# A change to a kernel

A Trainium2 kernel in raw Bass. Each change is traced through the code before it is run; then its result is given, and at the end why.

## The inputs

From the reference program:

~~~python
kernel_name = 'mk_decoder_postln_d1_seqx_r4_f1f54d'
~~~

The reference program's inputs, by name, type and shape:

~~~text
x: float32 [2, 512, 1024]
ctx_4096: float32 [2, 1024, 1024]
L0_attn_qkv_w: float32 [12288, 1024]
L0_attn_out_w: float32 [1024, 4096]
L0_attn_gate_w: float32 [4096, 1024]
L0_attn_norm_w: float32 [4096]
L0_xattn_x1_scale: float32 [1]
L0_xattn_x1_zp: float32 [1]
L0_xattn_x2_scale: float32 [1]
L0_xattn_x2_zp: float32 [1]
L0_ffn_up: float32 [16, 64, 256]
L0_ffn_down: float32 [16, 256, 64]
L0_ffn_perm: int32 [1024]
~~~

## The kernel

This version passes the check below. Parts that the changes do not touch are left out, as marked.

~~~python
# ... lines 1 to 6 stand in the diff
I32 = mybir.dt.int32
ALU = mybir.AluOpType
ACT = mybir.ActivationFunctionType
P = 128
B, S, D = 2, 512, 1024
KT = D // P
ST = S // P
H, HD = 32, 128
GH = 2
NG = H // GH
HT = S // 2
CTX = 1024
FH, FD, FM = 16, 64, 256
FP = FH * FD // P
HALF = 512
W_SCALE = 64.0
# ... lines 23 to 27 left out
LAYER_IDX, N_LAYERS = 1, 32
NSTAGE = 5
NH = 8
F_SCALE = 16.0
NX = 6
QT = KT // 2
# ... lines 34 to 36 left out
G_BLOCK = {0: 0, 2: 1, 3: 2, 1: 3}
# ... lines 38 to 47 left out
STAGGER = (1, 1)
# ... lines 49 to 57 stand in the diff
     "acc", "ctx_scaled", "ctx_clamped", "row_mm", "row", "norm_mm", "norm_var", "norm_eps", "norm_rstd",
     "resid", "stats", "aggr", "var_eps", "rstd", "shift", "normed", "q1_scaled", "q1_clamped", "q1_n", "q1_tmm",
# ... lines 60 to 67 stand in the diff
    + [f"gathered{b}_{p}" for b in range(B) for p in range(FP)]
)
HELD = ("held", 0)
# ... lines 71 to 77 stand in the diff
BESIDE_KV = {
    "p1": "a0 s2",
# ... lines 80 to 94 left out
        self.slots, self.free_at, self.at = list(slots), free_at, 0
    def take(self):
        assert any(self.free_at[slot] is not HELD for slot in self.slots)
        while self.free_at[self.slots[self.at]] is HELD:
            self.at = (self.at + 1) % len(self.slots)
        slot, self.at = self.slots[self.at], (self.at + 1) % len(self.slots)
        token, self.free_at[slot] = self.free_at[slot], HELD
        return slot, slot, token
    def give(self, slot, token):
        self.free_at[slot] = token
    def join(self, other):
        self.slots += other.slots
class Plan:
    def __init__(self):
        self.steps, self.value = [], {}
        self.bank_free = [None] * 8
        self.ring, self.main_ring, self.aring = (Ring(r, self.bank_free) for r in (range(3), range(3, 7), range(7, 8)))
# ... lines 112 to 122 left out
        self.sig_at, self.sig_free = 0, [None, None]
# ... lines 124 to 130 stand in the diff
        self.ssq_done, self.acc_done = ("ones_set", 1), {}
        self.ctx_done, self.stash = [None, None], None
        self.row_done, self.row_free = [None, None], [None, None]
        self.q1n_free, self.q1t_free = {}, {}
        self.x2_stored, self.x2_over = [[], []], [None, None]
        self.h_free, self.h_at = [None] * NH, 0
# ... lines 137 to 140 left out
    def tick(self, name, by=1):
        self.value[name] = self.value.get(name, 0) + by
        return name, self.value[name]
    def add(self, kind, **fields):
        fields["kind"] = kind
        self.steps.append(fields)
        return fields
    def load(self, b, s):
        i, slot, free = self.raw.take()
# ... lines 150 to 163 left out
        _, b, i = item["what"]
# ... lines 165 to 173 left out
        slot = self.loads % 2
# ... lines 175 to 177 left out
        self.unsplit.append(dict(what=what, slot=slot, landed=landed))
# ... lines 179 to 190 left out
        lo = self.tick("w_lo")
# ... lines 192 to 202 left out
        lo = self.tick("w_lo")
# ... lines 204 to 219 left out
        lo = self.tick("w_lo")
# ... lines 221 to 227 left out
        block, x, bank = PRODUCTS[i]
        free = {1: self.bank_free[0], 7: self.bank_free[2], 2: self.t_seeded, 6: self.t_seeded, 5: self.t_u3,
                4: self.t_u3, 3: self.t_c22}[i]
# ... lines 231 to 233 left out
        mm = self.t_mm[i] = self.tick("prod_mm")
# ... lines 235 to 252 left out
        place, sign = ((0, 1.0), (1, 1.0), (2, -1.0), (None, -1.0))[r]
# ... lines 254 to 259 left out
    def gate_out(self, r):
        done, place, sign = self.result(r)
# ... lines 262 to 264 left out
    def silu(self, done, place, sign, dst, dst_free):
        st = self.add("silu", done=done, place=place, sign=sign, silu=self.tick("silu"),
                      dst=dst, free=dst_free if isinstance(dst_free, list) else [dst_free], slot=self.late_slot,
                      hi=self.tick("qkv_hi"))
        return st["silu"], self.tick("qkv_lo")
    def qk_out(self, which, r):
# ... lines 271 to 302 stand in the diff
        self.release(place, lo)
        self.qk_done[("k", r // 2, b)] = lo
        self.add("v_turn_late", b=b, r=r, slot=self.late_slot, ready=lo, free=max(self.v_hl_free))
        turned = self.tick(f"v_late{b}", 32)
        if r == 1:
            self.v_done[b] = [[turned]] * GH
    def v_out(self, r):
        done, place, sign = self.result(r)
        silu, lo = self.silu(done, place, sign, ("v_unit", r), self.s_free if r == 2 else self.vo_free)
        self.release(place, lo)
        self.add("v_turn", r=r, ready=lo, free=max(self.v_hl_free))
        self.v_turned[r] = self.tick(f"v_turned{r}", 16)
        if r == 2:
# ... lines 316 to 322 stand in the diff
    def part_v(self, v, part):
# ... lines 324 to 326 left out
        before = (v["free"][0], v["free"][1], v.get("copied"), v.get("sub"))[part]
        mm = self.tick("v_mm")
# ... lines 329 to 340 left out
    def end_v(self, v, half):
# ... lines 342 to 348 stand in the diff
        self.part_v(v, 0)
# ... lines 350 to 354 left out
    def scores(self, n, unit, whole=False):
# ... lines 356 to 362 stand in the diff
            self.s_ready = self.tick("s_lo")
            self.main_ring.give(bank, self.s_ready)
            st["parts"].append(part)
        self.qk_free = self.scores_mm[unit] = part["mm"]
        self.decay_free[h % 2] = part["decayed"]
    def attend(self, n, unit, whole=False):
        h, b = n * GH + unit // 2, unit % 2
        i, bank, free = self.aring.take()
        gi = self.sig_at % 2
        self.sig_at += 1
        st = self.add("attend", h=h, b=b, bank=bank, free=free, s=self.s_ready, v=self.v_done[b][h % GH], gi=gi,
                      mm=self.tick("attend_mm"), sq_free=self.sig_free[gi], sq=self.tick("sq"), ssq_before=self.ssq_done,
                      whole=whole)
        if not whole:
            j, st["bank2"], st["free2"] = self.main_ring.take()
            st["state"], st["rate"] = self.st_done[h % GH], self.rate_ready[h % GH]
            st["inter_mm"], st["inter"], st["joined"] = self.tick("inter_mm"), self.tick("inter"), self.tick("joined")
            self.main_ring.give(j, st["inter"])
            self.rate_free[h % GH] = st["inter"]
            self.q_read = st["mm"]
        self.s_free = st["mm"]
        self.v_hl_free[b] = st["mm"]
        self.ssq_done = self.sig_free[gi] = self.tick("ssq")
        self.attended = dict(bank=bank, i=i, sq=st["sq"])
# ... lines 387 to 390 left out
    def gated(self, n, unit):
        h, b, bank = n * GH + unit // 2, unit % 2, self.attended["bank"]
        blocked = n < N_BLOCKED
        self.add("gated", h=h, b=b, bank=bank, sq=self.attended["sq"], gate=self.gate_done[h % GH], unit=unit,
                 blocked=blocked, free=[self.scores_mm[1 if unit < 2 else 3]] if blocked else [])
        done = self.gate_free[h % GH] = self.g_unit[unit] = self.tick("gated")
        if not blocked:
            done = self.split_block(G_BLOCK[unit], ("bank", bank), done)
        self.aring.give(self.attended["i"], done)
# ... lines 400 to 402 left out
        after = {S3: [self.g_unit[0], self.g_unit[1], self.g_done.get(0)], S2: [self.g_unit.get(3), self.g_done.get(S3)],
                 S1: [self.g_unit.get(3), self.g_summed], S4: [self.g_done.get(1), self.g_summed]}[block]
# ... lines 405 to 407 left out
        self.split_block(block, ("unit", {S3: 0, S2: 0, S1: 1, S4: 2}[block]), self.g_sums[block])
    def out_stage(self, n, s, stage):
        if stage == 0:
            taken = [self.main_ring.take() for _ in range(3)]
            self.out_at = dict(ring=[t[0] for t in taken], banks=[t[1] for t in taken], free=[t[2] for t in taken], read={})
        at = self.out_at
        free, read = at["free"], at["read"]
        before = {1: free[0], 7: free[2], 2: read.get("seed"), 6: read.get("seed"), 5: read.get("u2"), 4: read.get("p7"),
# ... lines 416 to 421 left out
        st = self.add("out_stage", n=n, s=s, stage=stage, products=products, banks=at["banks"], seed_free=free[1], adds=[])
        if stage == 0:
            read["seed"] = self.tick("out_seeded")
        def add(place, b, half, mm):
            key = (b, s, half)
            st["adds"].append(dict(place=place, b=b, half=half, mm=mm, before=self.acc_done.get(key)))
            self.acc_done[key] = self.tick("acc")
            return self.acc_done[key]
# ... lines 430 to 440 left out
    def out(self, n, b, s, half):
        i, bank, free = self.main_ring.take()
        st = self.add("out", n=n, b=b, s=s, half=half, bank=bank, free=free, w=self.vo_ready[1] if n < NG - 1 else self.late_ready,
                      gated=max(self.g_done[G_BLOCK[i * B + b]] for i in range(GH)), mm=self.tick("out_mm"),
                      before=self.acc_done.get((b, s, half)))
        self.acc_done[(b, s, half)] = self.tick("acc")
        self.main_ring.give(bank, self.acc_done[(b, s, half)])
        for i in range(GH):
            self.g_free[G_BLOCK[i * B + b]] = st["mm"]
        if n < NG - 1:
# ... lines 451 to 457 stand in the diff
            self.add("rate", h=n * GH + g, what=what, free=self.rate_free[g])
            self.rate_ready[g] = self.tick(f"rate_in{g}", 16)
# ... lines 460 to 463 left out
        st = self.add("context_row", b=b, ready=self.ctx_done[b], row_free=self.row_free[b], parts=[])
        for _ in range(2):
# ... lines 466 to 474 left out
        st = self.add("normalise", b=b, s=s, rstd=("rstd", self.steps_rstd(b, s)), shift=self.tick("shift"))
# ... lines 476 to 479 left out
        i, bank, free = self.ring.take()
        st = self.add("row_scale", b=b, s=s, bank=bank, free=free, ssq=self.ssq_done, mm=self.tick("norm_mm"),
                      var=self.tick("norm_var"))
# ... lines 483 to 486 left out
        st = self.add("residual", b=b, s=s, slot=j, rs=rs, landed=landed, acc=max(self.acc_done[(b, s, i)] for i in range(2)))
        done = self.tick("resid")
# ... lines 489 to 491 left out
        j, slot, free = self.raw.take()
        st = self.add("quantise", b=b, s=s, slot=slot, free=free, x=x1, scaled=self.tick("q1_scaled"),
                      clamped=self.tick("q1_clamped"), dst_free=self.q1n_free[(b, s % 2)])
# ... lines 495 to 497 left out
        i, bank, free = self.ring.take()
        st = self.add("q1_transpose", b=b, s=s, bank=bank, free=free, q1n=q1n, mm=self.tick("q1_tmm"),
                      dst_free=self.q1t_free[(b, s % 2)])
# ... lines 501 to 506 left out
        i, bank, free = self.ring.take()
        st = self.add("row_sum", b=b, s=s, bank=bank, free=free, q1t=q1t, ctx=self.ctx_done[b],
                      mm=self.tick("rsum_mm"), rsum=self.tick("rsum"), row=self.row_done[b])
        self.ring.give(i, st["rsum"])
        rowed = self.tick("rowed")
        st = self.add("ctx_product", b=b, s=s, rowed=rowed, parts=[])
        for _ in range(2):
# ... lines 514 to 521 left out
        j, slot, free = self.raw.take()
        st = self.add("x2_store", b=b, s=s, slot=slot, free=free, x2=x2, parts=[])
        for _ in range(2):
# ... lines 525 to 534 left out
        to_sum, to_add, begun, totals, done = [], [], [], [], []
# ... lines 536 to 622 left out
        st = self.add("last_stats", b=b, banks=[t[1] for t in totals], sum1=done[0], sum2=done[1], mean=self.tick("mean"),
                      spread=[self.tick("mean_spread") for _ in range(ST)], mean2=self.tick("mean2"),
                      var=self.tick("var"), var_c=self.tick("var_c"))
# ... lines 626 to 649 left out
def product_pair(plan, kind, n, slots, order=(1, 7, 2, 6, 5, 4, 3), b=None, put_off=()):
# ... lines 651 to 677 left out
def main_part(plan):
# ... lines 679 to 749 left out
    for n in range(1, NG):
        last, stashing = n == NG - 1, n <= B * KT // 2
        def score(i):
            return lambda: plan.scores(n - 1, UNITS[i])
        def attend(i):
            return lambda: plan.attend(n - 1, UNITS[i])
        def gated(i):
            return lambda: plan.gated(n - 1, UNITS[i])
        def stages(*steps):
            return [lambda step=step: plan.out_stage(n - 1, step // 4, step % 4) for step in steps]
        def out(*js):
            return [lambda j=j: plan.out(n - 1, j // 8, j // 2 % 4, j % 2) for j in js]
        def part(i):
            return lambda: split_pair(i)
        def gate(r):
# ... lines 765 to 771 stand in the diff
            return lambda: plan.turn_keys(g)
        def units(i):
            return [lambda: plan.split_unit(i)] if blocked else []
# ... lines 775 to 777 left out
            return [lambda: plan.split_sum(block)] if blocked else []
# ... lines 779 to 787 stand in the diff
        })
# ... lines 789 to 811 left out
        product_pair(plan, "k", n, {
            "p1": stages(4) + stages(5) + ([stash] if stashing else []),
# ... lines 814 to 822 stand in the diff
            "p1": stages(12) + [turn(1), part(1)],
            "p7": stages(13) + [part(2)],
# ... lines 825 to 833 left out
    plan.late_units_free = plan.pair_slot_free[late]
# ... lines 835 to 838 left out
    plan.first_mm = dict(plan.t_mm)
# ... lines 840 to 842 left out
    for slot in range(NSTAGE):
        plan.raw.free_at[slot] = plan.tmp_free if slot == 4 else plan.pair_slot_free[slot // 2]
# ... lines 845 to 847 left out
    plan.ring = plan.main_ring
# ... lines 849 to 868 left out
        free = [max(plan.v_hl_free), ("rowed", plan.value["rowed"])]
        plan.h_free[:] = [free] * 4 + [[plan.g_free[i]] for i in range(4)]
        plan.sum_free[1] = [plan.q1n_free[(0, 0)], plan.q1n_free[(0, 1)]]
# ... lines 872 to 875 left out
        plan.ring = plan.main_ring = Ring(range(7), plan.bank_free)
# ... lines 877 to 894 left out
    plan = Plan()
# ... lines 896 to 898 left out
class Chip:
    def __init__(self, nc, stack, dram):
        def sb(name, shape, dt):
            return stack.enter_context(nc.sbuf_tensor(name, shape, dt))
        self.dram = dram
        self.sem = {n: stack.enter_context(nc.semaphore(n)) for n in SEMAPHORES}
# ... lines 905 to 910 left out
        self.units = {name: sb(f"{name}_units", [P, GH, 2, B, S], F16) for name in ("q", "k")}
        self.gates = sb("gate_units", [P, GH, B, S], F32)
        self.sig32 = [sb(f"sig32_{i}", [P, S], F32) for i in range(2)]
        self.s7 = sb("p7_copy", [P, S], F32)
        self.s_kt = sb("scores_keys", [P, 7 * S], F16)
        self.v_hl = sb("v_split", [P, 2, 2, B, 2, GH, HD], F16)
        self.g = sb("gated_split", [P, 7, 2, S], F16)
        self.decay_sb = [sb(f"decay_sb{i}", [P, S], F32) for i in range(2)]
        self.ssq = sb("ssq", [P, B, S], F32)
        self.nw_sb = sb("norm_w_sb", [P, H], F32)
        self.ident32 = sb("ident32", [P, P], F32)
# ... lines 922 to 931 stand in the diff
        self.stats = late[:, 3 * P:3 * P + 12].rearrange("p (h k) -> p h k", h=2)
# ... lines 933 to 970 left out
        self.banks = [stack.enter_context(nc.psum_tensor(f"bank{i}", [P, HALF], F32)) for i in range(8)]
# ... lines 972 to 990 left out
        src = self.sums_pair[:, :] if part == 2 else self.raw_pair[:, slot, blocks]
# ... lines 992 to 998 left out
        src = self.sums_pair[:, :] if part == 2 else self.raw_pair[:, slot, blocks]
# ... lines 1000 to 1003 left out
        src = self.raw_pair[:, slot, 2 * part:2 * part + 2].rearrange("p c m -> p (c m)")
# ... lines 1005 to 1017 left out
        first, last = slice(0, QT), slice(QT, KT)
# ... lines 1019 to 1022 left out
    def placed(self, place):
        return self.s7[:, :] if place is None else self.banks[place][:, :]
    def split_targets(self, st):
        dst = st["dst"]
        if dst[0] == "kv":
            _, b, r = dst
# ... lines 1029 to 1032 left out
    def split_target(self, dst):
        if dst[0] == "v":
            return [self.v_hl[:, dst[2], n, dst[1]].rearrange("p i g d -> p (i g d)") for n in range(2)]
        if dst[0] == "v_unit":
            return [self.v_units[dst[1]][:, n * S:(n + 1) * S] for n in range(2)]
# ... lines 1038 to 1046 stand in the diff
        return self.small[:, st["b"] * ST + st["s"]]
# ... lines 1048 to 1054 stand in the diff
    if token is not None:
        engine.wait_ge(sem[token[0]], token[1])
def sync_program(sp, c, plan):
    sem = c.sem
    for st in plan.steps:
        kind = st["kind"]
        if kind == "load":
            until(sp, sem, st["free"])
            sp.dma_start(c.raw[st["slot"]][:, :], c.dram["x_n"][st["b"], st["s"]]).then_inc(sem[f"raw_in{st['slot']}"], 16)
        elif kind == "ffn_load":
            until(sp, sem, st["free"])
            sp.dma_start({"up": c.up_sb, "down": c.down_sb}[st["name"]], c.dram[st["name"]]).then_inc(sem["ffn_in"], 16)
        elif kind == "decay":
            slot = st["h"] % 2
            for token in st["free"]:
                until(sp, sem, token)
            sp.dma_start(c.decay_sb[slot][:, 0:st["width"]], c.dram["decay"][st["h"]][:, 0:st["width"]]
                         ).then_inc(sem[f"decay_in{slot}"], 16)
# ... lines 1073 to 1085 stand in the diff
            sp.dma_start(c.raw_pair[:, slot].rearrange("p (h c) m -> p h (c m)", h=GH),
                         c.pair_source(st["what"])).then_inc(sem[f"pair_in{slot}"], 16)
        elif kind == "v_turn":
            r = st["r"]
            sp.wait_ge(sem["qkv_lo"], st["ready"][1])
            until(sp, sem, st["free"])
            sp.dma_start(c.v_hl[:, r % 2, :, :, :, 1 - r // 2].rearrange("p n b i d -> p (n b i) d"),
                         c.v_units[r], transpose=True).then_inc(sem[f"v_turned{r}"], 16)
        elif kind == "v_turn_late":
            b, r = st["b"], st["r"]
            sp.wait_ge(sem["qkv_lo"], st["ready"][1])
            until(sp, sem, st["free"])
# ... lines 1098 to 1104 left out
                         c.stash_of(st["slot"])[1]).then_inc(sem["stash_out"], 16)
        elif kind == "ctx_load":
            b, i = st["b"], st["i"]
            until(sp, sem, st["free"])
# ... lines 1109 to 1116 left out
def three(pe, out, pairs, fresh=True):
    n = 3 * len(pairs)
    m = 0
    for (a_hi, a_lo), (b_hi, b_lo) in pairs:
        for a, b in ((a_hi, b_hi), (a_hi, b_lo), (a_lo, b_hi)):
            m += 1
            last = pe.matmul(out, a, b, start=fresh and m == 1, stop=m == n, skip_group_check=not fresh)
    return last
def tensor_program(pe, c, plan):
    sem = c.sem
    for st in plan.steps:
# ... lines 1128 to 1137 left out
            until(pe, sem, st["free"])
# ... lines 1139 to 1155 left out
            until(pe, sem, st["before"])
# ... lines 1157 to 1181 left out
        elif kind == "attend":
# ... lines 1183 to 1185 left out
            for token in st["v"]:
                until(pe, sem, token)
            whole, (_, s_hl, off) = st["whole"], c.scores_of(st)
# ... lines 1189 to 1201 stand in the diff
                pe.matmul(bank[:, to], vh, sl, start=False, stop=False)
# ... lines 1203 to 1217 stand in the diff
            until(pe, sem, st["free"])
            pe.wait_ge(sem["w_lo"], st["w"][1])
            pe.wait_ge(sem["g_lo"], st["gated"][1])
# ... lines 1221 to 1224 left out
        elif kind == "out_stage":
            cols = slice(st["s"] * P, (st["s"] + 1) * P)
            for p in st["products"]:
                block, w, place = OUT_PRODUCTS[p["i"]]
                out, fresh, last = c.banks[st["banks"][place]][:, :], p["i"] in (1, 7), p["i"] in (2, 3, 4)
                until(pe, sem, p["before"])
# ... lines 1231 to 1346 left out
def scalar_program(act, c, plan):
# ... lines 1348 to 1351 left out
    for st in plan.steps:
# ... lines 1353 to 1400 left out
        elif kind == "scores":
            groups, s_hl, off = c.scores_of(st)
            for group, part in zip(groups, st["parts"]):
                width, at = sum(width_of(j, st["whole"]) for j in group), off[group[0]]
                act.wait_ge(sem["decayed"], part["decayed"][1])
                until(act, sem, st["s_free"])
                act.activation(s_hl[:, 0, at:at + width], c.banks[part["bank"]][:, 0:width], ACT.Copy,
                               scale=1.0).then_inc(sem["s_hi"])
        elif kind == "attend":
# ... lines 1410 to 1412 left out
            if not st["whole"]:
                act.wait_ge(sem["joined"], st["joined"][1])
            act.activation(c.sig32[st["gi"]][:, :], bank[:, :], ACT.Square).then_inc(sem["sq"])
# ... lines 1416 to 1425 stand in the diff
            until(act, sem, st["free"])
            act.activation(c.g[:, st["block"], 0], c.g_source(st["src"]), ACT.Copy, scale=G_SCALE).then_inc(sem["g_hi"])
        elif kind == "out_stage":
            if st["stage"] == 0:
                act.wait_ge(sem["out_mm"], st["products"][0]["mm"][1])
                until(act, sem, st["seed_free"])
                act.activation(c.banks[st["banks"][1]][:, :], c.banks[st["banks"][0]][:, :], ACT.Copy).then_inc(sem["out_seeded"])
        elif kind == "wo_split":
            src, (hi, _) = c.wo_blocks(st["part"], st["slot"])
            for token in st["free"]:
                until(act, sem, token)
            act.wait_ge(sem[st["ready"][0]], st["ready"][1])
            act.activation(hi, src, ACT.Copy, scale=W_SCALE).then_inc(sem["w_hi"])
# ... lines 1439 to 1488 left out
def vector_program(dve, c, plan):
    sem = c.sem
    dve.memset(c.ssq[:, :, :], 0.0).then_inc(sem["ones_set"])
    def split_low(src, scale, hi, lo):
        return dve.scalar_tensor_tensor(out=lo, in0=src, scalar=scale, in1=hi, op0=ALU.mult, op1=ALU.subtract)
    for st in plan.steps:
# ... lines 1495 to 1568 left out
        elif kind == "quant_consts":
# ... lines 1570 to 1579 left out
            dve.tensor_tensor(c.kc, c.c1s, c.c2, ALU.mult).then_inc(sem["norm_eps"])
            dve.wait_ge(sem["norm_eps"], 3)
            dve.tensor_scalar(c.kc, c.kc, float(CTX), None, ALU.mult).then_inc(sem["quant_set"])
            dve.wait_ge(sem["quant_set"], 1)
        elif kind == "scores":
            slot = st["h"] % 2
            dve.wait_ge(sem[f"decay_in{slot}"], st["decay"][1])
            groups, s_hl, off = c.scores_of(st)
            for turn in range(len(groups) + 1):
                if turn < len(groups):
                    part, width = st["parts"][turn], 0
                    dve.wait_ge(sem["score_mm"], part["mm"][1])
                    if st["whole"]:
                        for j in groups[turn]:
                            n = S - P * j
                            ps = c.banks[part["bank"]][:, width:width + n]
                            ins = dve.tensor_tensor(ps, ps, c.decay_sb[slot][:, 0:n], ALU.mult)
# ... lines 1597 to 1604 stand in the diff
                    width, at = sum(width_of(j, st["whole"]) for j in group), off[group[0]]
                    dve.wait_ge(sem["s_hi"], part["hi"][1])
# ... lines 1607 to 1632 stand in the diff
        elif kind == "gated":
# ... lines 1634 to 1638 left out
            for token in st["free"]:
                until(dve, sem, token)
            dve.scalar_tensor_tensor(out=c.g32[st["unit"]] if st["blocked"] else bank[:, :], in0=bank[:, :],
                                     scalar=c.nw_sb[:, h:h + 1], in1=c.gate_at(st), op0=ALU.mult,
                                     op1=ALU.mult).then_inc(sem["gated"])
        elif kind == "g_split":
            hi, lo = (c.g[:, st["block"], i] for i in range(2))
            dve.wait_ge(sem["g_hi"], st["hi"][1])
            split_low(c.g_source(st["src"]), G_SCALE, hi, lo).then_inc(sem["g_lo"])
# ... lines 1648 to 1840 left out
def kernel(x, ctx_4096, L0_attn_qkv_w, L0_attn_out_w, L0_attn_gate_w, L0_attn_norm_w, L0_xattn_x1_scale,
# ... lines 1842 to 1845 left out
    def rows(a):
        return np.ascontiguousarray(a)
    x = np.asarray(x)
    xf = x.reshape(B * S, D)
    qkv = np.asarray(L0_attn_qkv_w).reshape(H, 3, HD, KT, P)
# ... lines 1851 to 1858 stand in the diff
        "w_qk": rows(qkv[:, 0:2].transpose(0, 1, 4, 3, 2).reshape(H, 2, P, KT * HD)),
        "w_v": rows(qkv[:, 2].reshape(NG, GH, HD, KT, P)[[0, NG - 1]].transpose(0, 4, 3, 1, 2).reshape(2, P, KT * GH * HD)),
        "w_vt": rows(qkv[:, 2].reshape(NG, GH, HD, KT, P)[:, ::-1].transpose(0, 1, 4, 3, 2).reshape(H, P, KT * HD)),
        "w_gate": rows(np.asarray(L0_attn_gate_w).reshape(H, HD, KT, P).transpose(0, 3, 2, 1).reshape(H, P, KT * HD)),
# ... lines 1863 to 1869 stand in the diff
            L0_xattn_x1_scale, L0_xattn_x1_zp, L0_xattn_x2_scale, L0_xattn_x2_zp)])[None, :], (P, 4))),
# ... lines 1871 to 1875 left out
    dram = {n: nc.dram_tensor(n, a.shape, mybir.dt.from_np(a.dtype), kind="ExternalInput").ap() for n, a in data.items()}
    dram["out"] = [nc.dram_tensor(f"out_t{b}", (D, S), F32, kind="ExternalOutput").ap() for b in range(B)]
    dram["ctx16"] = [nc.dram_tensor(f"ctx16_{b}", (P, KT * D), BF16, kind="Internal").ap() for b in range(B)]
    dram["scratch"] = [nc.dram_tensor(f"x2_t{b}", (D, S), F32, kind="Internal").ap() for b in range(B)]
# ... lines 1880 to 1882 left out
~~~

## The check

Each version is built for the chip and then run in the instruction-level simulator with its race detector on. The run must end, and the outputs must be finite and agree with the reference within bounds. A version can fail by a data race, a semaphore race, a deadlock, NaN or inf, wrong values, a read of memory that it has not written, or a refusal by the build. The simulator fills memory that was never written with NaN and refuses most reads of bytes that still belong to an earlier tile.

## Change 1, to the kernel above

~~~diff
--- before.py
+++ after.py
@@ -1,6 +1,7 @@
 import concourse.bass as bass
 from concourse import mybir
 from contextlib import ExitStack
+import math
 F32 = mybir.dt.float32
 F16 = mybir.dt.float16
 BF16 = mybir.dt.bfloat16
@@ -49,9 +50,11 @@
 SCORE_GROUPS = ((0,), (1, 3), (2,))
 S_OFF = {0: 0, 1: S, 3: 2 * S - P, 2: 2 * S}
 N_SCORES = sum(S - P * j for j in range(ST))
-HALF_GROUPS = ((0, 2), (1, 3))
-H_OFF = {0: 0, 2: HT, 1: 2 * HT, 3: 2 * HT + P}
-N_HALF = 2 * (HT + P)
+NC = ST
+CHUNK_GROUPS = ((0, 1, 2, 3),)
+C_OFF = {j: j * P for j in range(ST)}
+SLOPES = [(2.0 ** (-8.0 / H * (h + 1.0))) * (1.0 - LAYER_IDX / (N_LAYERS - 1 + 1e-5) + 1e-5) for h in range(H)]
+CARRY = [math.exp(-P * slope) for slope in SLOPES]
 SEMAPHORES = (
     ["const_in", "ones_set", "constants", "quant_set", "x_hi", "x_lo", "w_hi", "w_lo", "silu", "qkv_hi", "qkv_lo",
      "gate_sig", "score_mm", "decayed", "s_hi", "s_lo", "attend_mm", "sq", "gated", "g_sum", "g_hi", "g_lo", "ssq", "out_mm", "out_seeded",
@@ -60,8 +63,8 @@
      "q1_t", "rsum_mm", "rsum", "rowed", "x_mm", "x_acc", "t_mm", "t_copy", "ffn_in", "f_hi", "f_lo", "up_mm", "gelu", "down_mm", "y", "sum_act", "sum1", "sum2", "sq_last", "total_mm", "mean", "mean_spread", "mean_mm", "mean2", "var", "var_c",
      "rs", "rs_spread", "rs_mm", "y_sub", "y_mul", "stored", "bits_set", "x_t1", "x_t3", "x_t2", "x_t4", "pair_sum",
      "prod_mm", "seeded", "p7_copied", "u3", "c22", "v_mm", "v_copied", "v_sub",
-     "k_rate", "kd_hi", "kd_lo", "state_mm", "st_hi", "st_lo", "inter_mm", "inter", "joined"]
-    + [f"k_turned{h}" for h in range(GH)] + [f"rate_in{i}" for i in range(2)]
+     "k_rate", "kd_hi", "kd_lo", "state_mm", "carry", "carried", "st_hi", "st_lo", "inter_mm", "inter", "joined"]
+    + [f"k_turned{r}" for r in range(GH * 2)] + [f"rate_in{i}" for i in range(2)]
     + ["stashed", "stash_out"] + [f"ctx_in{b}" for b in range(B)] + [f"pair_in{i}" for i in range(2)] + [f"v_turned{r}" for r in range(GH * 2)] + [f"v_late{b}" for b in range(B)] + [f"xm_in{i}" for i in range(4)]
     + [f"raw_in{i}" for i in range(NSTAGE)] + [f"raw_out{i}" for i in range(NSTAGE)]
     + [f"decay_in{i}" for i in range(2)]
@@ -71,7 +74,7 @@
 FIRST = {
     "before": "x0 v0 t1 v1 l x2 p00 t3 p10 x1 p11 p01 x3 w0 t2 p02 w2 p12 x5 p03",
     "q": {"p1": "x4 x6 w1 e00", "p7": "l", "p6": "w0 w1 p13", "p5": "w2", "p4": "l", "p3": "w0"},
-    "k": {"p1": "e10", "p6": "w1 w2 l d0", "p5": "j0", "p3": "d1 c w0 j1"},
+    "k": {"p1": "e10", "p6": "w1 w2 l d0", "p5": "j0 d3", "p4": "j3 d2", "p3": "j2 d1 c w0 j1"},
     "gate": {"p2": "e01 e11", "p6": "s0", "p5": "g0", "p4": "w1 w2", "p3": "l g2 g3 g1"},
 }
 BEFORE_KV = "n8 n9 n11 n13 s0 n10"
@@ -124,7 +127,8 @@
         self.decay_ready, self.decay_free = {}, [None, None]
         self.v_done, self.v_hl_free, self.v_turned = [None, None], [None, None], [None] * GH * 2
         self.s_ready, self.s_free = None, None
-        self.q_read, self.kd, self.k_turned, self.st_done = None, {}, [None] * GH, [None] * GH
+        self.q_read, self.kd, self.k_turned, self.st_done = None, {}, [None] * GH * 2, [None] * GH
+        self.late_kd_free = None
         self.rate_ready, self.rate_free = [None, None], [None, None]
         self.g_done, self.g_free, self.g_split, self.scores_mm = {}, [None] * 7, None, {}
         self.g_unit, self.g_sums, self.g_summed = {}, {}, None
@@ -271,32 +275,41 @@
         done, place, sign = self.result(r)
         silu, lo = self.silu(done, place, sign, (which, r), [self.qk_free, self.g_split] if which == "k" else
                              [self.qk_free, self.q_read])
-        if which == "k" and r % 2 == 0:
-            self.kd[r // 2] = place, silu
+        if which == "k":
+            self.kd[r] = place, silu
         else:
             self.release(place, lo)
         for b in range(B):
             self.qk_done[(which, r // 2, b)] = lo
-    def decay_keys(self, g):
-        place, silu = self.kd[g]
+    def decay_keys(self, r):
+        place, silu = self.kd[r]
         gi = self.sig_at % 2
         self.sig_at += 1
-        self.add("k_decay", g=g, gi=gi, place=place, silu=silu, sig_free=self.sig_free[gi], rate=self.rate_ready[g])
-        rate = self.rate_free[g] = self.sig_free[gi] = self.tick("k_rate")
+        self.add("k_decay", r=r, gi=gi, place=place, silu=silu, sig_free=self.sig_free[gi], rate=self.rate_ready[r // 2])
+        rate = self.rate_free[r // 2] = self.sig_free[gi] = self.tick("k_rate")
         self.release(place, rate)
-        self.kd[g] = gi, rate
-    def turn_keys(self, g):
-        gi, rate = self.kd[g]
-        self.add("k_turn", g=g, gi=gi, rate=rate, free=self.s_free, hi=self.tick("kd_hi"), before=self.q_read)
+        self.kd[r] = gi, rate
+    def turn_keys(self, r):
+        gi, rate = self.kd[r]
+        free = self.late_kd_free if r % 2 else self.s_free
+        self.add("k_turn", r=r, gi=gi, rate=rate, free=free, hi=self.tick("kd_hi"), before=self.q_read)
         lo = self.sig_free[gi] = self.tick("kd_lo")
         self.steps[-1]["lo"] = lo
-        self.s_free = self.k_turned[g] = self.tick(f"k_turned{g}", 16)
-    def state(self, g):
-        i, bank, free = self.main_ring.take()
-        self.add("state", g=g, bank=bank, free=free, turned=self.k_turned[g], v=self.v_first[g],
-                 mm=self.tick("state_mm"), hi=self.tick("st_hi"))
-        self.st_done[g] = self.tick("st_lo")
+        self.k_turned[r] = self.tick(f"k_turned{r}", 16)
+        if r % 2:
+            self.late_kd_free = self.k_turned[r]
+        else:
+            self.s_free = self.k_turned[r]
+    def state(self, n, g):
+        (i, bank, free), (i2, bank2, free2) = self.main_ring.take(), self.main_ring.take()
+        gi = self.sig_at % 2
+        self.sig_at += 1
+        self.add("state", h=n * GH + g, g=g, gi=gi, sig_free=self.sig_free[gi], carry=self.tick("carry"), bank=bank, free=free, bank2=bank2, free2=free2,
+                 turned=self.k_turned[2 * g:2 * g + 2], v=self.v_first[g], v2=self.v_second[g], mm=self.tick("state_mm"),
+                 mm2=self.tick("state_mm"), second=self.tick("carried"), third=self.tick("carried"), hi=self.tick("st_hi"))
+        self.st_done[g] = self.sig_free[gi] = self.tick("st_lo")
         self.main_ring.give(i, self.st_done[g])
+        self.main_ring.give(i2, self.st_done[g])
     def kv_out(self, b, r):
         done, place, sign = self.result(r)
         silu, lo = self.silu(done, place, sign, ("kv", b, r), [self.qk_free, self.g_split, self.late_units_free])
@@ -316,7 +329,8 @@
             self.s_free = self.v_turned[r]
         if r == 1:
             self.v_done = [[self.v_turned[2:], self.v_turned[:2]] for _ in range(B)]
-            self.v_first = [[self.v_turned[2]], [self.v_turned[0]]]
+            self.v_first = [self.v_turned[2], self.v_turned[0]]
+            self.v_second = [self.v_turned[3], self.v_turned[1]]
     def begin_v(self, b):
         (_, bank0, free0), (_, bank1, free1) = self.main_ring.take(), self.main_ring.take()
         return dict(b=b, banks=(bank0, bank1), free=(free0, free1), mm=[None, None])
@@ -342,7 +356,7 @@
         bank = v["banks"][half]
         silu, done = self.silu(v["mm"][half], bank, 1.0, ("v", v["b"], half), self.v_hl_free[v["b"]])
         self.v_done[v["b"]] = [[done]] * GH
-        self.v_first = [[done]] * GH
+        self.v_first = self.v_second = [done] * GH
         self.main_ring.give(bank, done)
     def values(self, b):
         v = self.begin_v(b)
@@ -356,7 +370,7 @@
         h, b = n * GH + unit // 2, unit % 2
         st = self.add("scores", h=h, b=b, qk=max(self.qk_done[(name, unit // 2, b)] for name in ("q", "k")),
                       s_free=self.s_free, decay=self.decay_ready[h % 2], parts=[], whole=whole)
-        for _ in (SCORE_GROUPS if whole else HALF_GROUPS):
+        for _ in (SCORE_GROUPS if whole else CHUNK_GROUPS):
             i, bank, free = self.main_ring.take()
             part = dict(bank=bank, free=free, mm=self.tick("score_mm"), decayed=self.tick("decayed"),
                         hi=self.tick("s_hi"))
@@ -451,7 +465,7 @@
             self.vo_free = st["mm"]
     def load_decay(self, h, whole=False):
         slot = h % 2
-        self.add("decay", h=h, free=[self.decay_free[slot]] + ([self.rate_free[slot]] if whole else []), width=S if whole else HT)
+        self.add("decay", h=h, free=[self.decay_free[slot]] + ([self.rate_free[slot], self.q_read] if whole else []), width=S if whole else P)
         self.decay_ready[slot] = self.tick(f"decay_in{slot}", 16)
     def load_rates(self, n, what):
         for g in range(GH):
@@ -765,7 +779,7 @@
             return lambda: plan.gate_out(r)
         blocked = n <= N_BLOCKED
         def state(g):
-            return lambda: plan.state(g)
+            return lambda: plan.state(n - 1, g)
         def decay(g):
             return lambda: plan.decay_keys(g)
         def turn(g):
@@ -779,9 +793,10 @@
         def wo(part):
             return lambda: split_vo(part)
         product_pair(plan, "gate", n, {
-            "p1": [state(0), part(0), part(1)] + [part(2), wo_sum],
-            "p7": [attend(0), score(1), gated(0)],
-            "p6": units(0) + [attend(1), gated(1), score(2), state(1)],
+            "p1": [part(0), part(1)] + [part(2), wo_sum],
+            "p7": [state(0)],
+            "p2": [attend(0), score(1), gated(0)],
+            "p6": units(0) + [state(1), attend(1), gated(1), score(2)],
             "p5": [wo(0)],
             "p4": sums(S3) + [gate(0), attend(2), score(3), gated(2)] + split_sum(S3) + [wo(1)],
             "p3": [gate(1), wo(2)] + units(2),
@@ -814,9 +829,9 @@
             "p7": stages(6),
             "p2": stages(7),
             "p6": [part(0)] + stages(8) + [decay(0), part(1)] + stages(9),
-            "p5": stages(10) + [part(2)] + [turn(0)],
-            "p4": [decay(1)] + stages(11),
-            "p3": [part(0)],
+            "p5": stages(10) + [part(2)] + [turn(0), decay(3)],
+            "p4": [turn(3), decay(2)] + stages(11),
+            "p3": [part(0), turn(2), decay(1)],
         })
         plan.load_rates(n, "q")
         product_pair(plan, "v", n, {
@@ -922,10 +937,12 @@
         self.perm_sb = sb("perm_sb", [P, KT], I32)
         self.quant_sb = sb("quant_sb", [P, 4], F32)
         self.qc = sb("quant_consts", [P, 8], F32)
-        self.s_half = self.s_kt[:, 0:2 * N_HALF].rearrange("p (n s) -> p n s", n=2)
+        self.s_chunk = self.s_kt[:, 0:2 * S].rearrange("p (n s) -> p n s", n=2)
         self.s_hl = self.s_kt[:, 0:2 * N_SCORES].rearrange("p (n s) -> p n s", n=2)
         self.kd = self.s_kt[:, 0:2 * S]
         self.k_t = self.s_kt[:, 3 * S:7 * S].rearrange("p (h n b i d) -> p h n b i d", h=GH, n=2, b=B, i=2)
+        self.kd_late = self.s_kt[:, 2 * S:3 * S]
+        self.k_t3 = [self.decay_sb[g][:, HT:S].bitcast(F16).rearrange("p (n b d) -> p n b d", n=2, b=B) for g in range(GH)]
         late = self.s_kt[:, 5 * S:7 * S].bitcast(F32)
         self.ones32, self.neg_half = late[:, 0:P], late[:, P:P + ST]
         self.small = late[:, 2 * P:2 * P + 8 * B * ST].rearrange("p (t k) -> p t k", k=8)
@@ -1038,9 +1055,11 @@
         name, r = dst
         return [self.units[name][:, r // 2, n, :, r % 2 * HT:(r % 2 + 1) * HT] for n in range(2)]
     def rate(self, g, n):
-        return self.decay_sb[g][:, HT:S].unsqueeze(1).to_broadcast([P, n, HT])
+        return self.decay_sb[g][:, P:2 * P].unsqueeze(1).to_broadcast([P, n, P])
+    def keys_of(self, g, c):
+        return self.k_t[:, g, :, :, c] if c < 2 else self.k_t3[g]
     def scores_of(self, st):
-        return (SCORE_GROUPS, self.s_hl, S_OFF) if st["whole"] else (HALF_GROUPS, self.s_half, H_OFF)
+        return (SCORE_GROUPS, self.s_hl, S_OFF) if st["whole"] else (CHUNK_GROUPS, self.s_chunk, C_OFF)
     def gate_at(self, st):
         return self.gates[:, st["h"] % GH, st["b"]]
     def small_of(self, st):
@@ -1048,7 +1067,7 @@
     def stats_of(self, st):
         return self.stats
 def width_of(j, whole):
-    return S - P * j if whole else HT - P * (j % 2)
+    return S - P * j if whole else P
 def like(ap, dst):
     return ap if len(dst.shape) == 2 else ap.rearrange("p (b s) -> p b s", b=B)
 def until(engine, sem, token):
@@ -1073,13 +1092,17 @@
         elif kind == "rate":
             slot = st["h"] % 2
             until(sp, sem, st["free"])
-            sp.dma_start(c.decay_sb[slot][:, HT:S], c.dram["rates"][("k", "q").index(st["what"]), st["h"]]
+            sp.dma_start(c.decay_sb[slot][:, P:2 * P], c.dram["rates"][("k", "q").index(st["what"]), st["h"]]
                          ).then_inc(sem[f"rate_in{slot}"], 16)
         elif kind == "k_turn":
             sp.wait_ge(sem["kd_lo"], st["lo"][1])
             until(sp, sem, st["before"])
-            sp.dma_start(c.k_t[:, st["g"]].rearrange("p n b i d -> p (n b i) d"), c.kd,
-                         transpose=True).then_inc(sem[f"k_turned{st['g']}"], 16)
+            if st["r"] % 2 == 0:
+                sp.dma_start(c.k_t[:, st["r"] // 2].rearrange("p n b i d -> p (n b i) d"), c.kd,
+                             transpose=True).then_inc(sem[f"k_turned{st['r']}"], 16)
+            else:
+                sp.dma_start(c.k_t3[st["r"] // 2].rearrange("p n b d -> p (n b) d"), c.kd_late,
+                             transpose=True).then_inc(sem[f"k_turned{st['r']}"], 16)
         elif kind == "pair_load":
             slot = st["slot"]
             until(sp, sem, st["free"])
@@ -1189,13 +1212,17 @@
             if not whole:
                 until(pe, sem, st["free2"])
                 pe.wait_ge(sem["st_lo"], st["state"][1])
-                state = [c.k_t[:, st["h"] % GH, n, b, 0] for n in range(2)]
-                q = c.units["q"][:, st["h"] % GH, :, b, HT:S]
-                three(pe, c.banks[st["bank2"]][:, 0:HT], [(state, (q[:, 0], q[:, 1]))]).then_inc(sem["inter_mm"])
+                q = c.units["q"][:, st["h"] % GH, :, b]
+                for k in range(1, NC):
+                    state = c.keys_of(st["h"] % GH, k - 1)
+                    at = slice((k - 1) * P, k * P)
+                    mm = three(pe, c.banks[st["bank2"]][:, at], [((state[:, 0, b], state[:, 1, b]),
+                                                                  (q[:, 0, k * P:(k + 1) * P], q[:, 1, k * P:(k + 1) * P]))], k == 1)
+                mm.then_inc(sem["inter_mm"])
             for j in range(ST):
                 n = width_of(j, whole)
                 at, to = slice(off[j], off[j] + n), slice(j * P, j * P + n)
-                first, last = (j == 0, j == ST - 1) if whole else (j % 2 == 0, j % 2 == 1)
+                first, last = (j == 0, j == ST - 1) if whole else (True, True)
                 vh, vl = (c.v_hl[:, j // 2, n_, b, j % 2, st["h"] % GH] for n_ in range(2))
                 sh, sl = s_hl[:, 0, at], s_hl[:, 1, at]
                 pe.matmul(bank[:, to], vh, sh, start=first, stop=False)
@@ -1203,15 +1230,23 @@
                 mm = pe.matmul(bank[:, to], vl, sh, start=False, stop=last)
             mm.then_inc(sem["attend_mm"])
         elif kind == "state":
-            g, bank = st["g"], c.banks[st["bank"]]
+            g = st["g"]
+            def chunk(out, k, b, fresh):
+                return three(pe, out, [([c.keys_of(g, k)[:, n, b] for n in range(2)],
+                                        [c.v_hl[:, k // 2, n, b, k % 2, g] for n in range(2)])], fresh)
             until(pe, sem, st["free"])
-            until(pe, sem, st["turned"])
-            for token in st["v"]:
-                until(pe, sem, token)
+            until(pe, sem, st["turned"][0])
+            until(pe, sem, st["v"])
+            for k in range(2):
+                for b in range(B):
+                    at = (k * B + b) * HD
+                    mm = chunk(c.banks[st["bank"]][:, at:at + HD], k, b, at == 0)
+            mm.then_inc(sem["state_mm"])
+            until(pe, sem, st["free2"])
+            until(pe, sem, st["turned"][1])
+            until(pe, sem, st["v2"])
             for b in range(B):
-                mm = three(pe, bank[:, b * HD:(b + 1) * HD],
-                           [([c.k_t[:, g, n, b, i] for n in range(2)], [c.v_hl[:, 0, n, b, i, g] for n in range(2)])
-                            for i in range(2)])
+                mm = chunk(c.banks[st["bank2"]][:, b * HD:(b + 1) * HD], 2, b, b == 0)
             mm.then_inc(sem["state_mm"])
         elif kind == "out":
             cols = slice(st["s"] * P, (st["s"] + 1) * P)
@@ -1416,10 +1451,18 @@
         elif kind == "k_turn":
             act.wait_ge(sem["k_rate"], st["rate"][1])
             until(act, sem, st["free"])
-            act.activation(c.kd[:, 0:S], c.sig32[st["gi"]][:, :], ACT.Copy).then_inc(sem["kd_hi"])
+            n, dst = (HT, c.kd_late) if st["r"] % 2 else (S, c.kd)
+            act.activation(dst[:, 0:n], c.sig32[st["gi"]][:, 0:n], ACT.Copy).then_inc(sem["kd_hi"])
         elif kind == "state":
+            first, sig = c.banks[st["bank"]][:, 0:HT], c.sig32[st["gi"]]
             act.wait_ge(sem["state_mm"], st["mm"][1])
-            act.activation(c.k_t[:, st["g"], 0, :, 0], c.banks[st["bank"]][:, 0:B * HD].rearrange("p (b d) -> p b d", b=B),
+            until(act, sem, st["sig_free"])
+            act.activation(sig[:, 0:HT], first, ACT.Copy, scale=CARRY[st["h"]]).then_inc(sem["carry"])
+            act.activation(c.k_t[:, st["g"], 0, :, 0], first.rearrange("p (b d) -> p b d", b=B), ACT.Copy)
+            act.wait_ge(sem["carried"], st["second"][1])
+            act.activation(c.k_t[:, st["g"], 0, :, 1], sig[:, HT:S].rearrange("p (b d) -> p b d", b=B), ACT.Copy)
+            act.wait_ge(sem["carried"], st["third"][1])
+            act.activation(c.k_t3[st["g"]][:, 0], c.banks[st["bank2"]][:, 0:HT].rearrange("p (b d) -> p b d", b=B),
                            ACT.Copy).then_inc(sem["st_hi"])
         elif kind == "g_split":
             act.wait_ge(sem[st["ready"][0]], st["ready"][1])
@@ -1597,8 +1640,8 @@
                             width += n
                     else:
                         n = width_of(groups[turn][0], False)
-                        ps = c.banks[part["bank"]][:, 0:2 * n].rearrange("p (c s) -> p c s", c=2)
-                        ins = dve.tensor_tensor(ps, ps, c.decay_sb[slot][:, 0:n].unsqueeze(1).to_broadcast([P, 2, n]), ALU.mult)
+                        ps = c.banks[part["bank"]][:, 0:ST * n].rearrange("p (c s) -> p c s", c=ST)
+                        ins = dve.tensor_tensor(ps, ps, c.decay_sb[slot][:, 0:n].unsqueeze(1).to_broadcast([P, ST, n]), ALU.mult)
                     ins.then_inc(sem["decayed"])
                 if turn > 0:
                     group, part = groups[turn - 1], st["parts"][turn - 1]
@@ -1607,26 +1650,45 @@
                     split_low(c.banks[part["bank"]][:, 0:width], 1.0, s_hl[:, 0, at:at + width],
                               s_hl[:, 1, at:at + width]).then_inc(sem["s_lo"])
         elif kind == "k_decay":
-            k, src = (t.rearrange("p (b s) -> p b s", b=B) for t in (c.sig32[st["gi"]][:, :], c.placed(st["place"])))
+            out, src, g = c.sig32[st["gi"]][:, :], c.placed(st["place"]), st["r"] // 2
+            if st["r"] % 2:
+                out = out[:, 0:HT].rearrange("p (b s) -> p b s", b=B)
+                src = src.rearrange("p (b s) -> p b s", b=B)[:, :, 0:P]
+                rate = c.rate(g, B)
+            else:
+                out, src = (t.rearrange("p (c s) -> p c s", c=2 * B) for t in (out, src))
+                rate = c.rate(g, 2 * B)
             dve.wait_ge(sem["silu"], st["silu"][1])
             until(dve, sem, st["sig_free"])
             until(dve, sem, st["rate"])
-            dve.tensor_tensor(k, src, c.rate(st["g"], B), ALU.mult).then_inc(sem["k_rate"])
+            dve.tensor_tensor(out, src, rate, ALU.mult).then_inc(sem["k_rate"])
         elif kind == "k_turn":
             dve.wait_ge(sem["kd_hi"], st["hi"][1])
-            split_low(c.sig32[st["gi"]][:, :], 1.0, c.kd[:, 0:S], c.kd[:, S:2 * S]).then_inc(sem["kd_lo"])
+            n, dst = (HT, c.kd_late) if st["r"] % 2 else (S, c.kd)
+            split_low(c.sig32[st["gi"]][:, 0:n], 1.0, dst[:, 0:n], dst[:, n:2 * n]).then_inc(sem["kd_lo"])
         elif kind == "state":
-            hi, lo = (c.k_t[:, st["g"], n, :, 0] for n in range(2))
+            bank, sig, third = c.banks[st["bank"]], c.sig32[st["gi"]], c.banks[st["bank2"]][:, 0:HT]
+            dve.wait_ge(sem["carry"], st["carry"][1])
+            dve.tensor_tensor(sig[:, HT:S], sig[:, 0:HT], bank[:, HT:S], ALU.add).then_inc(sem["carried"])
+            dve.wait_ge(sem["state_mm"], st["mm2"][1])
+            dve.wait_ge(sem["carried"], st["second"][1])
+            dve.scalar_tensor_tensor(out=third, in0=sig[:, HT:S], scalar=CARRY[st["h"]], in1=third, op0=ALU.mult,
+                                     op1=ALU.add).then_inc(sem["carried"])
             dve.wait_ge(sem["st_hi"], st["hi"][1])
-            split_low(c.banks[st["bank"]][:, 0:B * HD].rearrange("p (b d) -> p b d", b=B), 1.0, hi, lo).then_inc(sem["st_lo"])
+            for k, src in enumerate((bank[:, 0:HT], sig[:, HT:S])):
+                hi, lo = (c.k_t[:, st["g"], n, :, k] for n in range(2))
+                split_low(src.rearrange("p (b d) -> p b d", b=B), 1.0, hi, lo)
+            hi, lo = (c.k_t3[st["g"]][:, n] for n in range(2))
+            split_low(third.rearrange("p (b d) -> p b d", b=B), 1.0, hi, lo).then_inc(sem["st_lo"])
         elif kind == "attend":
             if not st["whole"]:
-                tmp, bank = c.sig32[st["gi"]][:, 0:HT], c.banks[st["bank"]][:, HT:S]
+                tmp, bank = c.sig32[st["gi"]][:, 0:S - P], c.banks[st["bank"]][:, P:S]
                 dve.wait_ge(sem["inter_mm"], st["inter_mm"][1])
                 until(dve, sem, st["sq_free"])
                 until(dve, sem, st["rate"])
-                dve.tensor_tensor(tmp, c.banks[st["bank2"]][:, 0:HT], c.decay_sb[st["h"] % GH][:, HT:S],
-                                  ALU.mult).then_inc(sem["inter"])
+                dve.tensor_tensor(tmp.rearrange("p (c s) -> p c s", c=NC - 1),
+                                  c.banks[st["bank2"]][:, 0:S - P].rearrange("p (c s) -> p c s", c=NC - 1),
+                                  c.rate(st["h"] % GH, NC - 1), ALU.mult).then_inc(sem["inter"])
                 dve.wait_ge(sem["attend_mm"], st["mm"][1])
                 dve.wait_ge(sem["inter"], st["inter"][1])
                 dve.tensor_tensor(bank, bank, tmp, ALU.add).then_inc(sem["joined"])
@@ -1851,8 +1913,8 @@
     slope = (2.0 ** (-8.0 / H * (np.arange(H) + 1.0))) * (1.0 - LAYER_IDX / (N_LAYERS - 1 + 1e-5) + 1e-5)
     dist = np.arange(S)[None, :] - np.arange(P)[:, None]
     decay = np.where(dist >= 0, np.exp(-slope[:, None, None] * np.maximum(dist, 0)), 0.0).astype(np.float32)
-    step = np.arange(HT)
-    rates = np.exp(-slope[None, :, None] * np.stack([HT - 1 - step, step + 1])[:, None, :]).astype(np.float32)
+    step = np.arange(P)
+    rates = np.exp(-slope[None, :, None] * np.stack([P - 1 - step, step + 1])[:, None, :]).astype(np.float32)
     data = {
         "x_t": rows(xf.T.reshape(KT, P, B, 2, HT).transpose(1, 0, 3, 2, 4).reshape(P, KT, B * S)),
         "x_n": rows(xf.reshape(B, ST, P, D)),
@@ -1863,7 +1925,7 @@
         "w_out": rows(np.asarray(L0_attn_out_w).T.reshape(H, HD, D)),
         "norm_w": rows(np.asarray(L0_attn_norm_w).reshape(H, HD).T),
         "decay": decay,
-        "rates": rows(np.broadcast_to(rates[:, :, None, :], (2, H, P, HT))),
+        "rates": rows(np.broadcast_to(rates[:, :, None, :], (2, H, P, P))),
         "ident": np.eye(P, dtype=np.float32),
         "ctx_in": rows(np.asarray(ctx_4096).reshape(B, KT, P, D)),
         "quant": rows(np.broadcast_to(np.concatenate([np.asarray(a).reshape(1) for a in (
~~~

### Trace

1. Hunks in order.
- Constants: `HALF_GROUPS` becomes `CHUNK_GROUPS = ((0,1,2,3),)`, with `C_OFF`, `SLOPES` and `CARRY` new.
- Semaphores: `carry`, `carried` and four `k_turned{r}` (was two).
- `FIRST["k"]`: decays and turns in the order 0, 3, 2, 1.
- Plan: `decay_keys`, `turn_keys`, `state` (two main-ring banks and one `sig32` slot), `v_first`/`v_second`, `load_decay`.
- Main loop: `state(0)` in p7, `state(1)` before `attend(1)`; new turn slots.
- Chip: `s_chunk`, `kd_late` (2S:3S of `s_kt`), `k_t3` (upper half of `decay_sb`), rates at P:2P.
- Engines: `k_turn`, `attend`, `state`, `k_decay`. Data: rates of width P.

2. Do the layouts overlap? `s_kt` holds 7·512 = 3584 fp16. `s_chunk` and `kd` are 0:1024, `kd_late` 1024:1536, `k_t` 1536:3584 = 2048 = 2·2·2·2·128. `k_t3[g]` is 256 fp32 = 512 fp16 = 2·2·128, from byte 1024, which is 32-byte aligned. Decay uses 0:128, rates 128:256, `k_t3` 256:512. All are disjoint.

3. Mathematics. Key at step t of a chunk gets exp(-slope·(127-t)); the query side gets exp(-slope·(u+1)). The product is the distance u-t+128, right for the adjacent chunk. Each further chunk needs exp(-128·slope), which is `CARRY`. States: S1 = chunk 0, S2 = CARRY·S1 + chunk 1, S3 = CARRY·S2 + chunk 2. The code forms `sig[0:HT]` = CARRY·first, `sig[HT:S]` = that + `bank[HT:S]`, `third` = CARRY·`sig[HT:S]` + third. For h=0, CARRY is about 1e-45, finite.

4. Key chunks. Even r covers half 0 of both batches: four blocks of 128, order (b, i), hi then lo, giving (n b i) in the transpose. Odd r takes `[:, :, 0:P]`, which is chunk 2, in order (b); with n this gives four blocks. `keys_of(g, 2)[:, n, b]` reads exactly that. Values: `v_hl[:, k//2, n, b, k%2, g]` matches the index in `attend`.

5. Is `kd[r]` set when decayed? The printed order 1,7,2,6,5,4,3 and `v_out`, where r == 1 completes `v_done`, put r=1 last. The old main loop decayed r=2 in slot p4, and `gate(1)` reads result 1 in slot p3. The body of `product_pair` is left out; nothing printed contradicts r=3 in p5. `load_rates(n, "q")` follows the main loop's k pair, so `rate_free[g]` holds the last decay of each head.

6. `sig32` slots. Decay 0 takes a, 3 takes b, 2 takes a, 1 takes b. Decay 2 waits for `kd_lo` of turn 0, decay 1 for that of turn 3. In the gate pair, state 0 takes a, attend 0 takes b, state 1 takes a and waits for state 0's `st_lo`. ScalarE waits `sig_free`, and VectorE's write follows `carry`, so the chain is closed.

7. Can `kd` or `kd_late` be overwritten under its transpose? Turn 2's ScalarE copy waits `s_free` = `k_turned[0]`; turn 1 waits `late_kd_free` = `k_turned[3]`. Next trip's turn 3 waits `k_turned[1]`. VectorE's low half follows `kd_hi`. Scores start at 0:2S and wait `s_free`, at least `k_turned[2]`. Where `v_units[2]` lies is left out.

8. `k_t3` reuse. The transpose waits `before` = `q_read`, an `attend_mm` value. Inter matmuls precede attend matmuls on TensorE, whose matmuls complete in program order. The whole decay load over 0:512 now waits `q_read` beside `rate_free`. Both are set in the same `attend`, so a load placed late enough for the old rates is late enough for the third state.

9. `state` step by engine. TensorE: four chunk products into `bank`, tick `state_mm`; then wait `free2`, `turned[1]`, `v2`; two products into `bank2`, tick again. ScalarE: first tick, `sig_free`, carry; hi of S1; wait `carried` second; hi of S2; wait third; hi of S3, `st_hi`. VectorE: wait carry, add, `carried`; wait `mm2` and second; third; wait `st_hi`; three low splits, `st_lo`. Every wait points to something earlier, so no cycle. Hi of S1 overwrites chunk-0 keys only after the first `state_mm`; TensorE then reads only `k_t3`, whose overwrite follows `mm2` through third. The first two low splits carry no tick, but VectorE is a strict FIFO and `st_lo` sits on the last.

10. PSUM bits. In `state`, only `at == 0` starts; it clears the bank, and the later columns find their bits clear and overwrite, then add. `bank2` starts at b == 0. Inter starts at k == 1 only. In `attend` each j starts afresh: bits of finished columns are cleared, but their data stays and nothing more is added there. All sound.

11. Can two engines be in one bank? After `carry`, ScalarE's second instruction reads `first` (columns 0:256 of `bank`) while VectorE reads `bank[:, HT:S]`. Nothing orders these two. The Trainium skill's PSUM page says even read against read in one bank and quadrant can raise a collision on silicon. Yet both are reads, on disjoint columns, so no bytes race. Whether the detector counts read pairs is not shown. This stays a real doubt. In `bank2`, ScalarE waits third and VectorE waits `st_hi`: ordered.

12. Operands. Each VectorE op has at most one PSUM tensor input: inter reads `bank2` with an SBUF rate; the add reads sig and bank; third reads sig and `bank2`. PSUM writes are fp32. Transposes are 2-byte and all issued by SP, one stream.

13. Scores. One bank of 4·128 = 512 fp32, exactly 2 KiB. Decay broadcasts [P,4,P]; hi lands at 0:512 and lo in the second row. Inter covers 3·128 columns and joins at P:S. The TensorE `scores` lines are left out; widths come from `width_of`.

14. Ring and semaphores. State takes two of four main banks and gives both back in the plan before any attend. An assertion would need three held by an output stage then, but stages 12 and 13 run in the v pair, ahead of the next gate pair. `k_turned{r}` rises once a trip, after `q_read`, so after TensorE's wait in state. The semaphore list grows by four.

15. `v_first[0]` = `v_turned[2]`, `v_second[0]` = `v_turned[3]`. `v_turn` r=2 and 3 write halves 0 and 1 of head 1-r//2 = 0, as needed. In the first trip both are the last `qkv_lo`.

16. Weighing. No certain fault turned up. The riskiest new access is `k_t3` in `decay_sb`, closed by `self.q_read` in `load_decay` and by `before` in `k_turn`. The remaining doubt is the unordered pair of reads in step 11, possible as a bank conflict if reads count. A pass is the likelier forecast.

Verdict before the run: it passes the check (chance of passing: 70 in 100).

### Result

The version failed with a data race.

~~~text
PsumBankConflict: PSUM bank conflict (core 0): DVE READ(bank4) and the earlier Activation READ(bank4) both use PSUM bank 4, partitions 0-31, and nothing orders them: the earlier instruction is Activation instruction #73 and engine DVE is only synchronized with Activation instructions through #72.
Prior Instruction I-14528 : ACT Activation out=[dt.float16@scores_keys_set+1536:[[3584, 128], [256, 2], [1, 128]]] in=[dt.float32@bank4_set:[[512, 128], [1, 256]], 0, 1, 0] func=ActivationFunctionType.Copy 
Current Instruction I-18854 : DVE TensorTensor wait:S[carry]>=1 out=[dt.float32@sig32_0_set+256:[[512, 128], [1, 256]]] in=[dt.float32@sig32_0_set:[[512, 128], [1, 256]], dt.float32@bank4_set+256:[[512, 128], [1, 256]]] op=AluOpType.add  update:S[carried]++1
~~~

## Trying a fix

Step 11 found this: Activation #73 is the hi copy of `first` from bank 4, columns 0:256, and I-18854 is the VectorE add reading columns 256:512. `carry` covers only #72, the scaled copy. It must rise after both ScalarE reads, so the two copies change places.

~~~diff
--- before.py
+++ after.py
@@ -1457,7 +1457,7 @@
             first, sig = c.banks[st["bank"]][:, 0:HT], c.sig32[st["gi"]]
             act.wait_ge(sem["state_mm"], st["mm"][1])
+            act.activation(c.k_t[:, st["g"], 0, :, 0], first.rearrange("p (b d) -> p b d", b=B), ACT.Copy)
             until(act, sem, st["sig_free"])
             act.activation(sig[:, 0:HT], first, ACT.Copy, scale=CARRY[st["h"]]).then_inc(sem["carry"])
-            act.activation(c.k_t[:, st["g"], 0, :, 0], first.rearrange("p (b d) -> p b d", b=B), ACT.Copy)
             act.wait_ge(sem["carried"], st["second"][1])
             act.activation(c.k_t[:, st["g"], 0, :, 1], sig[:, HT:S].rearrange("p (b d) -> p b d", b=B), ACT.Copy)
~~~

ScalarE is a strict FIFO, so `carry` on the scaled copy now also covers the hi copy, and VectorE's add follows both reads of the bank. The hi copy still follows the first `state_mm`, after which TensorE no longer reads chunk 0's keys. No count or space changes. In `bank2` the reads are already ordered by the third tick and `st_hi`. The remaining risk is a fault later in the run that this one hid. Chance of passing: 80 in 100.

The patched version gave wrong values.

~~~text
output 0 (2, 512, 1024): relative error 7.264e-02 (under 2e-2 is asked for); farthest at (1, 1, 770): 1.1125249862670898 for -0.1238177940249443
~~~

### A second try, on top of the first

The bank conflict is gone; the fault it hid now shows. Token 1 sees no carried state, so the likely fault is shared. `out_stage` seeds `banks[1]` by a ScalarE copy, then product 6 adds there without a start. The Trainium skill's PSUM page says engine writes set no bits: the bank's last user must have left all 512 set. The new inter starts its bank and writes 384 columns. From `state(0)`, counting the four ring banks A to D, attend 2's inter takes A and score 3 takes B. With attend 3 likely next, on C, the stage takes D, A, B and seeds A: columns 384:512 lose the seed. Before, this position held the 512-wide group (0, 2). A repair can leave every bit set. The 256 columns of the state's `bank2` are mended alike.

~~~diff
--- before.py
+++ after.py
@@ -1219,4 +1219,6 @@
                     mm = three(pe, c.banks[st["bank2"]][:, at], [((state[:, 0, b], state[:, 1, b]),
                                                                   (q[:, 0, k * P:(k + 1) * P], q[:, 1, k * P:(k + 1) * P]))], k == 1)
+                mm = pe.matmul(c.banks[st["bank2"]][:, S - P:S], state[:, 0, b], q[:, 0, 0:P], start=False, stop=True,
+                               skip_group_check=True)
                 mm.then_inc(sem["inter_mm"])
             for j in range(ST):
@@ -1246,6 +1248,6 @@
             until(pe, sem, st["turned"][1])
             until(pe, sem, st["v2"])
-            for b in range(B):
-                mm = chunk(c.banks[st["bank2"]][:, b * HD:(b + 1) * HD], 2, b, b == 0)
+            for at in range(2 * B):
+                mm = chunk(c.banks[st["bank2"]][:, at * HD:(at + 1) * HD], 2, at % B, at == 0)
             mm.then_inc(sem["state_mm"])
         elif kind == "out":
~~~

Both banks now end with all 512 columns written by TensorE, so a later ScalarE seed is added to. The extra columns are read by nobody, and their operands are those already waited for or written; the ticks move to the last matmul. No count of ticks or banks changes. The doubt is the left-out `scores` start flags and slots of the q pair: a start per block would leave bits clear, and another place may hold the fault. Chance of passing: 72 in 100.

The patched version passed the check.

The pass confirms the swap of the copies and that the two bit-setting additions together remove the wrong values; the patched version was not run on a chip. It cures both faults, at the price of products nobody reads. Neither addition was tested alone. By the second try's count, `score(3)` retakes the state's `bank2` before the stage, so that part may be spare. The positions of attend 3 and the stages, and the `scores` start flags, rest on left-out lines.

## Why change 1 failed

Two rules decide the case, both from the Trainium skill's PSUM page. The first: two engines may not be in one bank and 32-partition quadrant together, reads included. ScalarE's queue is strict FIFO, so an increment on its last read of the bank also covers the reads before it.

The second: a start clears the `has_written` bits of the whole bank in the quadrants written, while a ScalarE or VectorE write sets none. A later matmul without a start adds to such a write only where the bit is set, and replaces it elsewhere. The seed of `out_stage` therefore depends on what TensorE last did in that bank. Before the change the order of the ring probably protected it, by handing the stage a bank that a full-width score group had used.

A chip would be harmed by both. Overlapping reads give status 1004 and mostly wrong data for the colliding readers. A lost seed gives wrong sums and no error. This kernel was not run on one.

The trace in hindsight. Step 11 found the exact pair, "Nothing orders these two", and then discounted it: "both are reads, on disjoint columns, so no bytes race". It let the lack of shared bytes weigh against the rule that it had just cited. The PSUM page says to guard by bank × quadrant, not by address. Step 16's "No certain fault turned up" was false: the printed `then_inc` and wait settled the lack of order, and the rule counts reads.

Step 10's "All sound" was too broad. It followed each new accumulation but not the next user of the bank. Step 14 counted the ring's banks for exhaustion only, and not which bank a stage would then seed. The wrong values after the first try, and the pass once the banks were written in full, bear out that this mattered.

Step 3's `CARRY` for h=0 is nearer 6e-46, harmless here.

To carry over. When a change adds an access to a PSUM bank quadrant that another engine also uses, check that the two are ordered: the increment that the later engine waits on must cover every earlier access by the other. On ScalarE or VectorE it may sit on the last of those accesses or on a later compute instruction of the same engine. Disjoint columns and read-only access do not excuse an unordered pair. When a change alters how wide a bank is written or the order in which banks are taken, also check each later nonzero ScalarE or VectorE seed: TensorE must have left the bits set in all columns that are added to.
